# Macaron block: gated expert feed-forwards around segmented attention, over a sequence

A Trainium2 kernel in raw Bass, and a series of changes to it. Each change is traced through the code, then its result is given.

The kernel alternates feed-forward passes of 36 slots (`FC`) with attentions of 38 slots (`SLOTS`), and every compute engine runs the same `program` with its own part of each slot. PE writes products and scores into eight PSUM banks, ACT and Vector read them, Pool adds and splits, and `prep` and `finish` steps for the next norm run beside the main work through `beside`. SP loads weights through a ring of six staging slots and moves `x1` and `x3` to and from DRAM. Counted semaphores such as `hid_silu`, `exp_done`, `t_copied`, `stats_ready` and `side_used` order the engines, with counts built from the pass index `f`, the attention index `a`, the arguments `n` and `m` and the slot. Some orders also rest on the Trainium skill's PSUM page, which states that the Scalar, Vector and GpSimd queues are strict FIFO.

## The inputs

The reference program's inputs, by name, type and shape:

~~~text
L0_attn_seq: float32 [8, 256, 128]
L0_attn_g_norm: float32 [128]
L0_attn_W_qkv: float32 [128, 3072]
L0_attn_W_out: float32 [1024, 128]
L0_attn_pm: float32 [2, 16, 16, 64]
L0_ffn_shared_w1: float32 [512, 128]
L0_ffn_shared_w2: float32 [128, 512]
L0_ffn_experts_w1: float32 [8, 512, 128]
L0_ffn_experts_w2: float32 [8, 128, 512]
L0_ffn_gate_w: float32 [8, 128]
~~~

## The kernel

This version passes the check below. Parts that the changes do not touch are left out, as marked.

~~~python
from contextlib import ExitStack
import concourse.bass as bass
from concourse import mybir
F32 = mybir.dt.float32
F32R = mybir.dt.float32r
BF16 = mybir.dt.bfloat16
ALU = mybir.AluOpType
ACT = mybir.ActivationFunctionType
AX_X = mybir.AxisListType.X
P = 128
N = 512
NT = N // P
HEADS, DH, SEG, PM = 16, 64, 64, 16
HP = HEADS // 2
PAIRS = HP * NT
KEYS = P + PM
OWN = (0, P + 2 * PM)
PERSISTENT = slice(P, P + 2 * PM)
EXPERTS = 8
FE = 1 + EXPERTS
FJ = 4
FC = FE * FJ
LN_EPS = 1e-5
RMS_EPS = 2.0 ** -23
MASKED = -1e30
QK_COLS = 3 * DH
Q_AT = 2 * FE
K_AT = Q_AT + HP * QK_COLS // N
V_AT = K_AT + HP * QK_COLS // N
OUT_AT = V_AT + 2
BLOCKS = OUT_AT + 2
STAGES = 8
LAG = 3
ACT_HI, POOL_HI = (0, 3), (1, 2)
GATES_AT = 3
SR = 4
HR = 3
PR = 3
LEAD = 6
UNITS = 4 * HP
TAIL = LAG + 1
HEAD = 4
BEGUN = 6
T_LAG, AV_LAG = 2, 3
O_LAG = NT - 1 + AV_LAG
W_LAG = O_LAG + 3
ACT_NORMS = UNITS - LEAD
SLOTS = NT * (HP - 1) + W_LAG + 1
PREP = {"stats": 0, "variance": 1, "rstd": 5, "x_hat": 6, "x_hat_rest": 7, "transpose": 10, "split": 10,
        "logits": 14, "copy": 14, "compare": 15, "ties": 16, "rank": 16, "chosen": 17, "centre": 17,
        "tanh": 20, "gates": 20, "gates_t": 24, "gates_split": 24}
LATE = 34
ROWS = range(PREP["logits"])
PREP_END = PREP["gates_split"] + 1
FINISH = {"transpose": 0, "add": 0}
def macaron(nc, x_in, weights, gate_w, g_norm, pm_k, pm_v, rotary, x_out):
    groups = x_in.shape[0] - 1
    ctx = ExitStack()
    with ctx:
        def sb(name, shape, dt=F32):
            return ctx.enter_context(nc.sbuf_tensor(name, shape, dt))
        def sem(name):
            return ctx.enter_context(nc.semaphore(name))
# ... lines 64 to 119 left out
        bank = [ctx.enter_context(nc.psum_tensor(f"bank{i}", [P, N], F32)) for i in range(8)]
# ... lines 121 to 145 left out
        def w1(part, e, j):
            return part[:, 2 * e * N + j * P:2 * e * N + (j + 1) * P]
        def w2(part, e, j):
            return part[:, (2 * e + 1) * N + j * P:(2 * e + 1) * N + (j + 1) * P]
        def y_bank(e, f, role):
            odd = f % 2 if isinstance(f, int) else 1 - role // 2
            return bank[4 + (e + odd) % 2][:]
        def wait(eng, s, value):
            if not isinstance(value, int) or value > 0:
                eng.wait_ge(s, value)
        def wait_apart(eng, *waits):
            for s, v in waits:
                wait(eng, s, v)
            eng.sem_inc(passed, 1)
        def program(eng, ffn_slot, ffn, attention, prep, finish, start):
            start()
            def routing(slot):
                at = PREP["logits"] + 2 * slot
                return range(at, at + 2) if slot < 4 else range(PREP["gates_t"], PREP_END) if slot == 5 else range(0)
            prep(ROWS, role=0, n=0, r=0, m=0, src=x1, loads=1)
            def beside_lead_in(slot):
                prep(routing(slot), role=0, n=0, r=0, m=0, src=x1, loads=1)
            ffn(beside_lead_in, f=0, role=0, m=0, before=None, splits=True)
            for c in range(FC, FC + TAIL):
                ffn_slot(c, f=0, role=0)
            finish(None, role=0, m=3, count=0, g=0)
            prep(None, role=1, n=1, r=0, m=4, src=x2)
            def beside_first_attention(slot):
                prep(slot - 3, role=0, n=2, r=1, m=5, src=x1, loads=2)
            attention(a=0, m=4, beside=beside_first_attention, before=None, then=dict(f=1, role=0, m=5))
            with eng.Fori(0, groups - 1) as g:
                def beside_first_ffn(slot):
                    finish(slot - 4, role=1, m=10 * g + 8, count=g, g=g)
                    prep(slot - 7, role=2, n=3 * g + 3, r=2 * g + 2, m=10 * g + 9, src=x3)
                ffn(beside_first_ffn, f=2 * g + 1, role=0, m=10 * g + 5, before="attention", attentions=g + 1)
                def beside_second_ffn(slot):
                    finish(slot - 5, role=0, m=10 * g + 12, count=2 * g + 1, g=g)
                    prep(slot - 7, role=1, n=3 * g + 4, r=g + 1, m=10 * g + 13, src=x2)
                    prep(slot - 11, role=0, n=3 * g + 5, r=2 * g + 3, m=10 * g + 14, src=x1, loads=g + 3)
                ffn(beside_second_ffn, f=2 * g + 2, role=2, m=10 * g + 9, before=dict(f=2 * g + 1, role=0))
                def beside_attention(slot):
                    finish(slot - 4, role=2, m=10 * g + 17, count=2 * g + 2, g=g)
                attention(a=g + 1, m=10 * g + 13, beside=beside_attention, before=dict(f=2 * g + 2, role=2),
                          then=dict(f=2 * g + 3, role=0, m=10 * g + 14))
            g = groups - 1
            finish(None, role=1, m=10 * g + 8, count=g, g=g)
            prep(ROWS, role=2, n=3 * g + 3, r=2 * g + 2, m=10 * g + 9, src=x3)
            def beside_last_ffn(slot):
                prep(routing(slot), role=2, n=3 * g + 3, r=2 * g + 2, m=10 * g + 9, src=x3)
            ffn(beside_last_ffn, f=2 * g + 1, role=2, m=10 * g + 9, before=None, unused=HEAD)
            for c in range(FC, FC + TAIL):
                ffn_slot(c, f=2 * g + 1, role=2, unused=HEAD)
            finish(None, role=2, m=10 * g + 12, count=2 * g + 1, g=g)
        def steps_of(slot, schedule):
            slots = range(PREP_END) if slot is None else slot if isinstance(slot, range) else [slot]
            return [step for step, at in schedule.items() if at in slots]
        block = ctx.enter_context(nc.Block())
        @block.sync
        def _(sp):
            sp.sem_inc(st_out, 16)
            sp.dma_start(x1[:], x_in[0]).then_inc(ld_x, 16)
            sp.dma_start(gate_raw[:], gate_w).then_inc(ld_gate, 16)
            for b, blk in enumerate(split_order()):
                slot = b % (STAGES - 2)
                if b == blocks_before(1):
                    sp.dma_start(x_hat_stage(values), pm_v).then_inc(ld_pmv, 16)
                    for dst, src in ((g_col[:], g_norm), (pmk_sb[:], pm_k), (tables[:], rotary)):
                        sp.dma_start(dst, src).then_inc(ld_small, 16)
                if b >= STAGES - 2:
                    sp.wait_ge(split_lo, b - (STAGES - 2) + 1)
                sp.dma_start(stage(values, slot), weights[:, blk * N:(blk + 1) * N]).then_inc(ld_w[slot], 16)
            sp.wait_ge(side_used, 4)
            sp.dma_start(x1[:], x_in[1]).then_inc(ld_x, 16)
            with sp.Fori(0, groups - 1) as g:
                wait_apart(sp, (side_used, 10 * g + 13))
                sp.dma_start(x1[:], x_in[2:][g]).then_inc(ld_x, 16)
                wait_apart(sp, (side_used, 10 * g + 18))
                sp.dma_start(x_out[g], x3[:]).then_inc(st_out, 16)
            sp.wait_ge(side_used, 10 * (groups - 1) + 13)
            sp.dma_start(x_out[groups - 1], x3[:]).then_inc(st_out, 16)
            sp.wait_ge(st_out, 16 * (groups + 1))
            sp.wait_ge(ld_x, 16 * (groups + 1))
        @block.tensor
        def _(pe):
            def split3(out, lhs_hi, lhs_lo, rhs_hi, rhs_lo, start, stop):
                nc.tensor.matmul(out, lhs_hi, rhs_hi, start=start, stop=False)
                nc.tensor.matmul(out, lhs_hi, rhs_lo, start=False, stop=False)
                return nc.tensor.matmul(out, lhs_lo, rhs_hi, start=False, stop=stop)
            def start():
                pe.wait_ge(consts_pool, 1)
            def first_product(c, f, role, m, unused=0):
                if c == 0:
                    pe.wait_ge(side_used, m + 1)
                e, j = divmod(c, FJ)
                wait(pe, hid_silu, FC * f + unused + c - 3)
                split3(bank[c % 4][:], w1(w_hi, e, j), w1(w_lo, e, j), norm_hi[role][:],
                       norm_lo[role][:], True, True).then_inc(hid_made, 1)
            def spread_gates(e, f, role, m, attentions):
                if e == 1:
                    pe.wait_ge(side_used, m + 3)
                    if attentions is not None:
                        pe.wait_ge(yatt_copied, attentions)
                wait(pe, gcols_copied, EXPERTS * f + e - 1)
                nc.tensor.matmul(bank[6][:], pick[:, e - 1:e].broadcast_to([DH, P]),
                                 gates_t[role // 2][:], start=True, stop=True).then_inc(gcols_made, 1)
            def ffn_slot(c, f, role, m=None, begun=0, attentions=None, unused=0, splits=False):
                if splits and c < FC and c % FJ == 0:
                    pe.wait_ge(split_lo, blocks_before(c // FJ + 1))
                if FJ <= c < FC and c % FJ == GATES_AT:
                    spread_gates(c // FJ, f, role, m, attentions)
                if begun <= c < FC:
                    first_product(c, f, role, m, unused)
                if LAG <= c < FC + LAG:
                    d = c - LAG
                    e, j = divmod(d, FJ)
                    if j == 0:
                        wait(pe, y_used, FE * f + e - 1)
                    pe.wait_ge(hid_lo, FC * f + d + 1)
                    split3(y_bank(e, f, role), w2(w_hi, e, j), w2(w_lo, e, j), h_hi[:, d % HR, :],
                           h_lo[:, d % HR, :], j == 0, j == FJ - 1).then_inc(down_done, 1)
            def ffn(beside, f, role, m, before, attentions=None, unused=0, splits=False):
                for c in range(FC):
                    ffn_slot(c, f, role, m, BEGUN if before == "attention" else 0, attentions, unused, splits)
                    if isinstance(before, dict) and c < TAIL:
                        ffn_slot(FC + c, **before)
                    if beside:
                        beside(c)
            def attention(a, m, beside, before, then):
# ... lines 274 to 287 left out
                def project(w):
                    hp, j = divmod(w, 4)
                    if w >= 2:
                        pe.wait_ge(rot_mul, UNITS * a + w - 1)
                    at = (Q_AT, K_AT)[j // 2] * N + hp * QK_COLS + j % 2 * DH
                    parts = [x[:, at:at + P] for x in (w_hi, w_lo)]
                    split3(bank[w % 2][:], *parts, xh[:], xl[:], True, True).then_inc(proj_made, 1)
                def scores(s):
                    hp, p = divmod(s, NT)
                    if p == 0:
                        pe.wait_ge(q_ready, HP * a + hp + 1)
                        pe.wait_ge(k_ready, HP * a + hp + 1)
                    if s >= 2:
                        pe.wait_ge(exp_done, 2 * (PAIRS * a + s - 1))
                    else:
                        pe.wait_ge(v_copied, 2 * NT * a + 2 * NT)
                    out = bank[2 + s % 2][:, 0:2 * KEYS]
                    nc.tensor.matmul(out, ident_bf[:], mask_bf[:], start=True, stop=False)
                    nc.tensor.matmul(out, q_rot[hp % 2][:, p * P:(p + 1) * P],
                                     k_diag[hp % 2][:, p], start=False, stop=True).then_inc(s_made, 1)
                def transpose(s):
                    pe.wait_ge(p_ready, PAIRS * a + s + 1)
                    if s >= 1:
                        pe.wait_ge(t_copied, PAIRS * a + s)
                    for h in range(2):
                        nc.tensor.transpose(bank[4][:, h * P:(h + 1) * P], probs[s % PR][:, OWN[h]:OWN[h] + P], ident[:])
                    nc.tensor.transpose(bank[4][0:6 * PM, 2 * P:3 * P], pm_parts[:, s % 2, :].bitcast(F32),
                                        ident[:]).then_inc(t_made, 1)
                def weigh_values(s):
                    hp, p = divmod(s, NT)
# ... lines 318 to 329 left out
                def times_w_out(hp):
                    pe.wait_ge(o_lo, HP * a + hp + 1)
                    cols = slice(OUT_AT * N + hp * P, OUT_AT * N + (hp + 1) * P)
                    split3(bank[6][:], w_hi[:, cols], w_lo[:, cols], h_hi[:, hp % 2, :], h_lo[:, hp % 2, :],
                           hp == 0, hp == HP - 1).then_inc(wout_done, 1)
# ... lines 335 to 338 left out
                        project(v)
                    values_unit(v)
                    if before and v < TAIL:
                        ffn_slot(FC + v, **before)
                for s in range(SLOTS):
                    if s < PAIRS:
                        scores(s)
                    if s + LEAD < UNITS:
                        project(s + LEAD)
                    if 0 <= s - PAIRS < BEGUN:
                        first_product(s - PAIRS, **then)
                    if 0 <= s - T_LAG < PAIRS:
                        transpose(s - T_LAG)
                    if 0 <= s - AV_LAG < PAIRS:
                        weigh_values(s - AV_LAG)
                    if s >= W_LAG and (s - W_LAG) % NT == 0:
                        times_w_out((s - W_LAG) // NT)
                    beside(s)
            def prep(slot, role, n, r, m, src, loads=None):
                for step in steps_of(slot, PREP):
                    if step == "transpose":
                        pe.wait_ge(xhat_ready, n + 1)
                        wait(pe, side_used, m)
                        for t in range(NT):
                            last = nc.tensor.transpose(side[:, t * P:(t + 1) * P], x_hat[:, t, :], ident[:])
                        last.then_inc(side_made, 1)
                    if step == "logits" and role != 1:
                        pe.wait_ge(side_used, m + 1)
                        if isinstance(n, int):
                            pe.wait_ge(consts_dve, 1)
                        for t in range(NT):
                            rows = slice(t * P, (t + 1) * P)
                            last = split3(side[:, t * EXPERTS:(t + 1) * EXPERTS], norm_hi[role][:, rows],
                                          norm_lo[role][:, rows], gate_hi[:], gate_lo[:], True, True)
                        last.then_inc(side_made, 1)
                    if step == "gates_t" and role != 1:
                        pe.wait_ge(gates_ready, r + 1)
                        pe.wait_ge(side_used, m + 2)
                        for t in range(NT):
                            last = nc.tensor.transpose(side[0:EXPERTS, t * P:(t + 1) * P], gates[:, t, :], ident[:])
                        last.then_inc(side_made, 1)
            def finish(slot, role, m, count, g):
                for step in steps_of(slot, FINISH):
                    if step == "transpose":
                        if role == 1:
                            pe.wait_ge(yatt_copied, count + 1)
                        else:
                            pe.wait_ge(acc_added, EXPERTS * (count + 1))
                        pe.wait_ge(side_used, m)
                        for t in range(NT):
                            last = nc.tensor.transpose(side[:, t * P:(t + 1) * P], acc[:, t * P:(t + 1) * P], ident[:])
                        last.then_inc(side_made, 1)
            program(nc.tensor, ffn_slot, ffn, attention, prep, finish, start)
        @block.scalar
        def _(act):
            def split_block(b, blk):
                slot = b % (STAGES - 2)
                act.wait_ge(ld_w[slot], 16 * (b // (STAGES - 2) + 1))
                nc.scalar.activation(w_hi[:, blk * N:(blk + 1) * N], stage(values, slot), ACT.Copy).then_inc(split_hi, 1)
            order = split_order()
            def start():
                for b in range(blocks_before(1) + 1):
                    split_block(b, order[b])
                act.wait_ge(ld_gate, 16)
                nc.scalar.activation(gate_hi[:], gate_raw[:], ACT.Copy).then_inc(consts_act, 1)
                act.wait_ge(consts_pool, 2)
                nc.scalar.activation(pick[:], pick_raw[:], ACT.Copy)
                act.wait_ge(ld_small, 16 * 3)
            def silu(c, f, role, unused=0):
                act.wait_ge(hid_made, FC * f + (BEGUN if unused else 0) + c + 1)
                wait(act, hid_lo, FC * f + c - SR + 1)
                nc.scalar.activation(hidden[:, c % SR, :], bank[c % 4][:], ACT.Silu).then_inc(hid_silu, 1)
            def hidden_hi(d, f, unused=0):
                act.wait_ge(hid_silu, FC * f + unused + d + 1)
                nc.scalar.activation(h_hi[:, d % HR, :], hidden[:, d % SR, :], ACT.Copy).then_inc(hid_hi_act, 1)
            def ffn_slot(c, f, role, begun=0, unused=0):
                if begun <= c < FC:
                    silu(c, f, role, unused)
                d = c - 1
                if (1 if begun else 0) <= d < FC and d % FJ in ACT_HI:
                    wait(act, down_done, FC * f + d - HR + 1)
                    hidden_hi(d, f, unused)
                if FJ <= c < FC and c % FJ == GATES_AT:
                    e = c // FJ
                    act.wait_ge(gcols_made, EXPERTS * f + e)
                    wait(act, y_used, FE * f + e - 1)
                    nc.scalar.activation(gate_cols[e % 2], bank[6][:], ACT.Copy).then_inc(gcols_copied, 1)
            def ffn(beside, f, role, m, before, attentions=None, unused=0, splits=False):
                for c in range(FC):
                    if splits and split_at(c) is not None:
                        split_block(split_at(c), order[split_at(c)])
                    elif splits and c == LATE:
                        act.wait_ge(ld_pmv, 16)
                        nc.scalar.activation(pmv_sb[:], x_hat_stage(values), ACT.Copy).then_inc(consts_act, 1)
                    ffn_slot(c, f, role, HEAD if before == "attention" else 0, unused)
                    if isinstance(before, dict) and c < TAIL:
                        ffn_slot(FC + c, **before)
                    if beside:
                        beside(c)
                if role == 2 or splits:
                    nc.scalar.activation(warm[:], minus_half[:, 0:1], ACT.Exp)
            def attention(a, m, beside, before, then):
                for v in range(2 * NT):
                    if before and v < TAIL:
                        ffn_slot(FC + v, **before)
                    t, half = divmod(v, 2)
                    act.wait_ge(v_made, 2 * NT * a + v + 1)
                    nc.scalar.activation(values[:, t, half * N:(half + 1) * N], v_bank[v % 3][:],
                                         ACT.Copy).then_inc(v_copied, 1)
                def exps(s):
                    act.wait_ge(max_ready, PAIRS * a + s + 1)
                    if s >= PR:
                        act.wait_ge(t_made, PAIRS * a + s - PR + 1)
                    for h in range(2):
                        nc.scalar.activation(probs[s % PR][:, h * KEYS:(h + 1) * KEYS], bank[2 + s % 2][:, h * KEYS:(h + 1) * KEYS],
                                             ACT.Exp, bias=neg_max[:, s % 4, h:h + 1],
                                             accum_out=row_sum[:, s % 4, h:h + 1]).then_inc(exp_done, 1)
                def copy_transposed(s):
                    hp, p = divmod(s, NT)
                    act.wait_ge(t_made, PAIRS * a + s + 1)
                    if s >= 2:
                        act.wait_ge(av_done, PAIRS * a + s - 1)
                    nc.scalar.activation(pm_t[hp % 2][:, p * P:(p + 1) * P], bank[4][0:6 * PM, 2 * P:3 * P], ACT.Copy)
                    nc.scalar.activation(probs_t[:, s % 2, :], bank[4][:, 0:2 * P], ACT.Copy).then_inc(t_copied, 1)
                def copy_output(hp):
                    act.wait_ge(av_done, PAIRS * a + NT * (hp + 1))
                    if hp >= 1:
                        act.wait_ge(o_lo, HP * a + hp)
                    nc.scalar.activation(acc[:], bank[5][:], ACT.Copy).then_inc(o_raw, 1)
                def normalise_second(s):
                    act.wait_ge(inv_ready, PAIRS * a + s + 1)
                    part = probs[s % PR][:, KEYS:2 * KEYS]
                    nc.scalar.activation(part, part, ACT.Copy, scale=row_inv[:, s % 4, 1:2]).then_inc(norm_done_act, 1)
                for s in range(SLOTS):
                    if 0 <= s - 1 < ACT_NORMS:
                        normalise_second(s - 1)
                    if s < PAIRS:
                        exps(s)
                    if 0 <= s - T_LAG < PAIRS:
                        copy_transposed(s - T_LAG)
                    if s >= O_LAG and (s - O_LAG) % NT == 0 and (s - O_LAG) // NT < HP:
                        copy_output((s - O_LAG) // NT)
                    if 0 <= s - PAIRS < HEAD:
                        if s == PAIRS:
                            act.wait_ge(k_ready, HP * (a + 1))
                        silu(s - PAIRS, then["f"], then["role"])
                    if s == PAIRS + HEAD:
                        act.wait_ge(wout_done, HP * a + HP - 1)
                        hidden_hi(0, then["f"])
                    beside(s)
                act.wait_ge(wout_done, HP * (a + 1))
                nc.scalar.activation(acc[:], bank[6][:], ACT.Copy).then_inc(yatt_copied, 1)
            def prep(slot, role, n, r, m, src, loads=None):
                for step in steps_of(slot, PREP):
                    if step == "split":
                        act.wait_ge(side_made, m + 1)
                        scale = g_col[:, 0:1] if role == 1 else 1.0
                        nc.scalar.activation(norm_hi[role][:], side[:], ACT.Copy, scale=scale).then_inc(norm_hi_ready, 1)
                    if step == "tanh" and role != 1:
                        act.wait_ge(centred_ready, r + 1)
                        nc.scalar.activation(tanhs[:], centred[:], ACT.Tanh).then_inc(tanh_ready, 1)
                    if step == "gates_split" and role != 1:
                        act.wait_ge(side_made, m + 3)
                        nc.scalar.activation(gates_t[role // 2][0:EXPERTS, :], side[0:EXPERTS, :],
                                             ACT.Copy).then_inc(gates_hi_ready, 1)
            def finish(slot, role, m, count, g):
                pass
            program(nc.scalar, ffn_slot, ffn, attention, prep, finish, start)
        @block.vector
        def _(dve):
            order = split_order()
            def split_block(b, blk):
                slot = b % (STAGES - 2)
                dve.wait_ge(split_hi, b + 1)
                cols = slice(blk * N, (blk + 1) * N)
                nc.vector.tensor_tensor(w_lo[:, cols], stage(values, slot), w_hi[:, cols].bitcast(F32),
                                        ALU.subtract).then_inc(split_lo, 1)
            def start():
                for i in range(2):
                    nc.vector.memset(gates_t[i][:].bitcast(F32), 0.0)
                    nc.vector.memset(k_diag[i][:], 0.0)
            def split_gate():
                dve.wait_ge(consts_act, 1)
                nc.vector.tensor_tensor(gate_lo[:], gate_raw[:], gate_hi[:].bitcast(F32), ALU.subtract).then_inc(consts_dve, 1)
                dve.wait_ge(consts_pool, 3)
                dve.wait_ge(ld_small, 16 * 3)
            def split_persistent():
                dve.wait_ge(consts_act, 2)
                low = slice(4 * PM, 6 * PM)
                nc.vector.tensor_tensor(pmv_sb[low], x_hat_stage(values)[low], pmv_sb[low].bitcast(F32),
                                        ALU.subtract).then_inc(consts_dve, 1)
            def use_output(e, f, role):
                dve.wait_ge(down_done, FC * f + FJ * (e + 1))
                y = y_bank(e, f, role)
                if e == 0:
                    nc.vector.tensor_scalar(acc[:], y, 0.5, None, ALU.mult).then_inc(y_used, 1)
                else:
                    dve.wait_ge(gcols_copied, EXPERTS * f + e)
                    if e >= 3:
                        dve.wait_ge(acc_added, EXPERTS * f + e - 2)
                    nc.vector.tensor_tensor(gated[e % 2], y, gate_cols[e % 2], ALU.mult).then_inc(y_used, 1)
            def ffn_slot(c, f, role, unused=0):
                if c < FC:
                    dve.wait_ge(hid_silu, FC * f + unused + c + 1)
                    halves = FC // 2 * f + FJ // 2 * (c // FJ)
                    if c % FJ in ACT_HI:
                        extra = 1 if unused else 0
                        dve.wait_ge(hid_hi_act, halves + ACT_HI.index(c % FJ) + 1 + extra)
                    else:
                        dve.wait_ge(hid_hi_pool, halves + POOL_HI.index(c % FJ) + 1)
                    wait(dve, down_done, FC * f + c - HR + 1)
                    nc.vector.tensor_tensor(h_lo[:, c % HR, :], hidden[:, c % SR, :],
                                            h_hi[:, c % HR, :].bitcast(F32), ALU.subtract).then_inc(hid_lo, 1)
                if FJ - 1 + LAG <= c < FC + LAG and (c - LAG) % FJ == FJ - 1:
                    use_output((c - LAG) // FJ, f, role)
            def ffn(beside, f, role, m, before, attentions=None, unused=0, splits=False):
                if splits:
                    for b in range(blocks_before(1) + 1):
                        split_block(b, order[b])
                    split_gate()
                for c in range(FC):
                    if splits and split_at(c) is not None:
                        split_block(split_at(c), order[split_at(c)])
                    elif splits and c == LATE:
                        split_persistent()
                    ffn_slot(c, f, role, unused)
                    if isinstance(before, dict) and c < TAIL:
                        ffn_slot(FC + c, **before)
                    if beside:
                        beside(c)
            def attention(a, m, beside, before, then):
                def rotate(w):
                    hp, j = divmod(w, 4)
                    dve.wait_ge(proj_made, UNITS * a + w + 1)
                    if j == 0:
                        wait(dve, q_ready, HP * a + hp)
                    if j == 2:
                        wait(dve, k_ready, HP * a + hp)
                    table = tables[:, j:j + 1, :].broadcast_to([P, 2, N // 2])
                    nc.vector.tensor_tensor(hidden[:, j, :].rearrange("p (b n) -> p b n", b=2),
                                            bank[w % 2][:].rearrange("p (b n) -> p b n", b=2), table,
                                            ALU.mult).then_inc(rot_mul, 1)
                def find_max(s):
                    dve.wait_ge(s_made, PAIRS * a + s + 1)
                    nc.vector.tensor_reduce(neg_max[:, s % 4, :], bank[2 + s % 2][:, 0:2 * KEYS].rearrange(
                        "p (h k) -> p h k", h=2), AX_X, ALU.max, negate=True).then_inc(max_ready, 1)
                def invert_sums(s):
                    dve.wait_ge(exp_done, 2 * (PAIRS * a + s + 1))
                    nc.vector.reciprocal(row_inv[:, s % 4, :], row_sum[:, s % 4, :]).then_inc(inv_ready, 1)
                def normalise(s):
                    dve.wait_ge(inv_ready, PAIRS * a + s + 1)
                    for h in range(1 if s < ACT_NORMS else 2):
                        part = probs[s % PR][:, h * KEYS:(h + 1) * KEYS]
                        last = nc.vector.tensor_scalar(part, part, row_inv[:, s % 4, h:h + 1], None, ALU.mult)
                    last.then_inc(norm_done, 1)
                def persistent_parts(s):
                    return (probs[s % PR][:, PERSISTENT],
                            pm_parts[:, s % 2, :].rearrange("p (i k) -> p i k", i=3))
# ... lines 597 to 603 left out
                def persistent_lo(s):
                    raw, parts = persistent_parts(s)
                    dve.wait_ge(parts_hi, PAIRS * a + s + 1)
                    nc.vector.tensor_tensor(parts[:, 1, :], raw, parts[:, 0, :].bitcast(F32), ALU.subtract).then_inc(p_ready, 1)
                def output_low(hp):
                    dve.wait_ge(o_hi, HP * a + hp + 1)
                    nc.vector.tensor_tensor(h_lo[:, hp % 2, :], acc[:], h_hi[:, hp % 2, :].bitcast(F32),
                                            ALU.subtract).then_inc(o_lo, 1)
# ... lines 612 to 632 left out
                    beside(s)
            LINKS = 5
            def prep(slot, role, n, r, m, src, loads=None):
                for step in steps_of(slot, PREP):
                    if step == "stats":
                        if role == 0:
                            dve.wait_ge(ld_x, 16 * loads)
                        else:
                            dve.wait_ge(side_used, m)
                        wait(dve, stats_ready, n)
                        for t in range(NT):
                            last = nc.vector.bn_stats(stats[:, t, :], src[:, t, :])
                        last.then_inc(norm_self, 1)
                    if step == "variance":
                        wait_apart(dve, (norm_self, n + 1))
                        for t in range(NT):
                            last = nc.vector.bn_aggr(mean_vars[role % 2][:, t, :], stats[:, t, :])
                        last.then_inc(stats_ready, 1)
                    if step in ("x_hat", "x_hat_rest"):
                        if step == "x_hat":
# ... lines 653 to 656 left out
                        if step == "x_hat_rest":
                            last.then_inc(xhat_ready, 1)
                    if step == "split":
                        dve.wait_ge(norm_hi_ready, n + 1)
# ... lines 661 to 668 left out
                    def link(ins, done):
                        ins.then_inc(prep_self, 1)
                        dve.wait_ge(prep_self, LINKS * r + done)
# ... lines 672 to 703 left out
                        part = gates_t[role // 2]
                        nc.vector.tensor_tensor(part[32:32 + EXPERTS, :], side[0:EXPERTS, :],
                                                part[0:EXPERTS, :].bitcast(F32), ALU.subtract).then_inc(side_used, 1)
            def finish(slot, role, m, count, g):
                for step in steps_of(slot, FINISH):
                    if step == "add":
                        dve.wait_ge(side_made, m + 1)
                        old, new = ((x1, x2), (x2, x3), (x3, x3))[role]
                        if role == 1:
                            wait(dve, st_out, 16 * g + 16)
                        nc.vector.tensor_tensor(new[:], side[:].rearrange("p (t d) -> p t d", t=NT), old[:],
                                                ALU.add).then_inc(side_used, 1)
            program(nc.vector, ffn_slot, ffn, attention, prep, finish, start)
        @block.gpsimd
        def _(pool):
            done = [0]
            def link(ins):
                done[0] += 1
                ins.then_inc(pool_self, 1)
                pool.wait_ge(pool_self, done[0])
            def start():
                nc.gpsimd.memset(minus_half[:], -0.5)
                link(nc.gpsimd.memset(ident[:], 0.0))
                nc.gpsimd.affine_select(out=ident[:], in_=ident[:], compare_op=ALU.not_equal, fill=1.0, base=0,
                                        pattern=[[-1, P]], channel_multiplier=1).then_inc(consts_pool, 1)
                link(nc.gpsimd.memset(pick_raw[:], 0.0))
                link(nc.gpsimd.affine_select(out=pick_raw[:], in_=pick_raw[:], compare_op=ALU.not_equal, fill=1.0,
                                             base=0, pattern=[[-1, EXPERTS]], channel_multiplier=1))
                nc.gpsimd.affine_select(out=pick_raw[:], in_=pick_raw[:], compare_op=ALU.not_equal, fill=1.0,
                                        base=-32, pattern=[[-1, EXPERTS]], channel_multiplier=1).then_inc(consts_pool, 1)
                pool.wait_ge(consts_pool, 2)
            def later_constants():
                nc.gpsimd.memset(below[:], 1.0)
# ... lines 737 to 753 left out
                pool.sem_inc(consts_pool, 1)
                pool.wait_ge(ld_small, 16 * 3)
            def add_output(e, f):
                pool.wait_ge(y_used, FE * f + e + 1)
                if e >= 2:
                    pool.wait_ge(acc_added, EXPERTS * f + e - 1)
                nc.gpsimd.tensor_tensor(acc[:], acc[:], gated[e % 2], ALU.add).then_inc(acc_added, 1)
            def ffn_slot(c, f, role, unused=0):
                if c < FC and c % FJ in POOL_HI:
                    wait_apart(pool, (hid_silu, FC * f + unused + c + 1), (down_done, FC * f + c - HR + 1))
                    nc.gpsimd.tensor_scalar(h_hi[:, c % HR, :], hidden[:, c % SR, :], 1.0, 1.0,
                                            ALU.mult, ALU.mult).then_inc(hid_hi_pool, 1)
                d = c - LAG - 1
                if d >= 2 * FJ - 1 and d % FJ == FJ - 1:
                    add_output(d // FJ, f)
            def ffn(beside, f, role, m, before, attentions=None, unused=0, splits=False):
                if splits:
                    later_constants()
                if before == "attention":
                    pool.wait_ge(wout_done, HP * attentions)
                for c in range(FC):
                    ffn_slot(c, f, role, unused)
                    if isinstance(before, dict) and c < TAIL:
                        ffn_slot(FC + c, **before)
                    if beside:
                        beside(c)
            def attention(a, m, beside, before, then):
                def add_products(w):
                    hp, j = divmod(w, 4)
                    if j == 1:
                        pool.wait_ge(rot_mul, UNITS * a + w + 1)
                        if hp >= 2:
                            pool.wait_ge(s_made, PAIRS * a + NT * (hp - 1))
                        nc.gpsimd.tensor_tensor(q_rot[hp % 2], hidden[:, 0, :], hidden[:, 1, :],
                                                ALU.add).then_inc(q_ready, 1)
                    if j == 3:
                        pool.wait_ge(rot_mul, UNITS * a + w + 1)
                        if hp >= 2:
                            pool.wait_ge(s_made, PAIRS * a + NT * (hp - 1))
                        nc.gpsimd.tensor_tensor(hidden[:, 2, :], hidden[:, 2, :], hidden[:, 3, :],
                                                ALU.add).then_inc(k_added, 1)
                        wait_apart(pool, (k_added, HP * a + hp + 1))
                        for h in range(2):
                            nc.gpsimd.tensor_scalar(k_diag[hp % 2][:, :, OWN[h]:OWN[h] + P],
# ... lines 798 to 802 left out
                def output_hi(hp):
                    waits = [(o_raw, HP * a + hp + 1)]
                    if hp >= 2:
                        waits.append((wout_done, HP * a + hp - 1))
                    wait_apart(pool, *waits)
                    nc.gpsimd.tensor_scalar(h_hi[:, hp % 2, :], acc[:], 1.0, 1.0, ALU.mult, ALU.mult).then_inc(o_hi, 1)
                if before:
# ... lines 810 to 813 left out
                for s in range(SLOTS):
                    if s >= O_LAG and (s - O_LAG) % NT == 0 and (s - O_LAG) // NT < HP:
                        output_hi((s - O_LAG) // NT)
                    if s + LEAD < UNITS:
                        add_products(s + LEAD)
                    beside(s)
            def prep(slot, role, n, r, m, src, loads=None):
                for step in steps_of(slot, PREP):
                    if step == "rstd":
                        wait_apart(pool, (stats_ready, n + 1), (xhat_ready, n))
                        factor, term = (1 + RMS_EPS, LN_EPS * RMS_EPS) if role == 1 else (1.0, LN_EPS)
                        nc.gpsimd.tensor_scalar(rstd[:, 0, :], mean_vars[role % 2][:, :, 1], factor, term,
                                                ALU.mult, ALU.add).then_inc(rstd_self, 1)
                        wait_apart(pool, (rstd_self, n + 1))
                        nc.gpsimd.tensor_tensor(rstd[:, 1, :], rstd[:, 0, :], minus_half[:], ALU.pow).then_inc(rstd_ready, 1)
            def finish(slot, role, m, count, g):
                pass
            program(nc.gpsimd, ffn_slot, ffn, attention, prep, finish, start)
def stage(values, slot):
    return values[:, slot // 2, slot % 2 * N:(slot % 2 + 1) * N]
def x_hat_stage(values):
    return values[0:96, NT - 1, :].rearrange("p (h d) -> p h d", h=HP)
def blocks_before(experts):
    rest = BLOCKS - Q_AT
    experts = min(experts, FE)
    return 2 * experts + (rest * (experts - 1) + FE - 2) // (FE - 1)
def split_at(c):
    b = blocks_before((c + 1) // FJ + 1) + (c + 1) % FJ
    return b if b < blocks_before((c + 1) // FJ + 2) else None
def split_order():
    order = []
    for e in range(FE):
        order += [2 * e, 2 * e + 1]
        while len(order) < blocks_before(e + 1):
            order.append(Q_AT + len(order) - 2 * (e + 1))
    return order
def kernel(L0_attn_seq, L0_attn_g_norm, L0_attn_W_qkv, L0_attn_W_out, L0_attn_pm,
           L0_ffn_shared_w1, L0_ffn_shared_w2, L0_ffn_experts_w1, L0_ffn_experts_w2, L0_ffn_gate_w):
# ... lines 852 to 889 left out
    for name, a in ins.items():
        arrays[name] = np.ascontiguousarray(a)
        args.append(nc.dram_tensor(name, a.shape, mb.dt.from_np(a.dtype), kind="ExternalInput").ap())
    args.append(nc.dram_tensor("out", shape, mb.dt.float32, kind="ExternalOutput").ap())
# ... lines 894 to 898 left out
~~~

## The check

Each version is built for the chip and then run in the instruction-level simulator with its race detector on. The run must end, and the outputs must be finite and agree with the reference within bounds. A version can fail by a data race (a PSUM bank conflict among them), a semaphore race, a deadlock, NaN or inf, wrong values, a read of memory that it has not written, or a refusal by the build. The simulator fills memory that was never written with NaN and refuses most reads of bytes that still belong to an earlier tile.

## Change 1, to the kernel above

~~~diff
--- before.py
+++ after.py
@@ -29,7 +29,8 @@
 V_AT = K_AT + HP * QK_COLS // N
 OUT_AT = V_AT + 2
 BLOCKS = OUT_AT + 2
-STAGES = 8
+STAGES = 6
+AHEAD = 2
 LAG = 3
 ACT_HI, POOL_HI = (0, 3), (1, 2)
 GATES_AT = 3
@@ -41,6 +42,7 @@
 TAIL = LAG + 1
 HEAD = 4
 BEGUN = 6
+BEGUN_AT = (30,31,32,33,35,37)
 T_LAG, AV_LAG = 2, 3
 O_LAG = NT - 1 + AV_LAG
 W_LAG = O_LAG + 3
@@ -206,13 +208,13 @@
             sp.dma_start(x1[:], x_in[0]).then_inc(ld_x, 16)
             sp.dma_start(gate_raw[:], gate_w).then_inc(ld_gate, 16)
             for b, blk in enumerate(split_order()):
-                slot = b % (STAGES - 2)
+                slot = b % STAGES
                 if b == blocks_before(1):
-                    sp.dma_start(x_hat_stage(values), pm_v).then_inc(ld_pmv, 16)
+                    sp.dma_start(pmv_stage(values), pm_v).then_inc(ld_pmv, 16)
                     for dst, src in ((g_col[:], g_norm), (pmk_sb[:], pm_k), (tables[:], rotary)):
                         sp.dma_start(dst, src).then_inc(ld_small, 16)
-                if b >= STAGES - 2:
-                    sp.wait_ge(split_lo, b - (STAGES - 2) + 1)
+                if b >= STAGES:
+                    sp.wait_ge(split_lo, b - STAGES + 1)
                 sp.dma_start(stage(values, slot), weights[:, blk * N:(blk + 1) * N]).then_inc(ld_w[slot], 16)
             sp.wait_ge(side_used, 4)
             sp.dma_start(x1[:], x_in[1]).then_inc(ld_x, 16)
@@ -345,8 +347,8 @@
                         scores(s)
                     if s + LEAD < UNITS:
                         project(s + LEAD)
-                    if 0 <= s - PAIRS < BEGUN:
-                        first_product(s - PAIRS, **then)
+                    if s in BEGUN_AT:
+                        first_product(BEGUN_AT.index(s), **then)
                     if 0 <= s - T_LAG < PAIRS:
                         transpose(s - T_LAG)
                     if 0 <= s - AV_LAG < PAIRS:
@@ -354,8 +356,16 @@
                     if s >= W_LAG and (s - W_LAG) % NT == 0:
                         times_w_out((s - W_LAG) // NT)
                     beside(s)
+            def keep_busy(times):
+                for _ in range(times):
+                    nc.tensor.matmul(bank[6][:, 0:P], ident[:], ident[:], start=True, stop=True)
             def prep(slot, role, n, r, m, src, loads=None):
+                alone = slot is None or slot is ROWS
                 for step in steps_of(slot, PREP):
+                    if step == "stats" and alone:
+                        keep_busy(22 if isinstance(n, int) and n == 0 else 18)
+                    if step == "split" and alone:
+                        keep_busy(8 if isinstance(n, int) and n == 0 else 4)
                     if step == "transpose":
                         pe.wait_ge(xhat_ready, n + 1)
                         wait(pe, side_used, m)
@@ -392,12 +402,12 @@
         @block.scalar
         def _(act):
             def split_block(b, blk):
-                slot = b % (STAGES - 2)
-                act.wait_ge(ld_w[slot], 16 * (b // (STAGES - 2) + 1))
+                slot = b % STAGES
+                act.wait_ge(ld_w[slot], 16 * (b // STAGES + 1))
                 nc.scalar.activation(w_hi[:, blk * N:(blk + 1) * N], stage(values, slot), ACT.Copy).then_inc(split_hi, 1)
             order = split_order()
             def start():
-                for b in range(blocks_before(1) + 1):
+                for b in range(blocks_before(1) + AHEAD):
                     split_block(b, order[b])
                 act.wait_ge(ld_gate, 16)
                 nc.scalar.activation(gate_hi[:], gate_raw[:], ACT.Copy).then_inc(consts_act, 1)
@@ -429,7 +439,7 @@
                         split_block(split_at(c), order[split_at(c)])
                     elif splits and c == LATE:
                         act.wait_ge(ld_pmv, 16)
-                        nc.scalar.activation(pmv_sb[:], x_hat_stage(values), ACT.Copy).then_inc(consts_act, 1)
+                        nc.scalar.activation(pmv_sb[:], pmv_stage(values), ACT.Copy).then_inc(consts_act, 1)
                     ffn_slot(c, f, role, HEAD if before == "attention" else 0, unused)
                     if isinstance(before, dict) and c < TAIL:
                         ffn_slot(FC + c, **before)
@@ -508,7 +518,7 @@
         def _(dve):
             order = split_order()
             def split_block(b, blk):
-                slot = b % (STAGES - 2)
+                slot = b % STAGES
                 dve.wait_ge(split_hi, b + 1)
                 cols = slice(blk * N, (blk + 1) * N)
                 nc.vector.tensor_tensor(w_lo[:, cols], stage(values, slot), w_hi[:, cols].bitcast(F32),
@@ -525,7 +535,7 @@
             def split_persistent():
                 dve.wait_ge(consts_act, 2)
                 low = slice(4 * PM, 6 * PM)
-                nc.vector.tensor_tensor(pmv_sb[low], x_hat_stage(values)[low], pmv_sb[low].bitcast(F32),
+                nc.vector.tensor_tensor(pmv_sb[low], pmv_stage(values)[low], pmv_sb[low].bitcast(F32),
                                         ALU.subtract).then_inc(consts_dve, 1)
             def use_output(e, f, role):
                 dve.wait_ge(down_done, FC * f + FJ * (e + 1))
@@ -553,7 +563,7 @@
                     use_output((c - LAG) // FJ, f, role)
             def ffn(beside, f, role, m, before, attentions=None, unused=0, splits=False):
                 if splits:
-                    for b in range(blocks_before(1) + 1):
+                    for b in range(blocks_before(1) + AHEAD):
                         split_block(b, order[b])
                     split_gate()
                 for c in range(FC):
@@ -710,7 +720,7 @@
                         dve.wait_ge(side_made, m + 1)
                         old, new = ((x1, x2), (x2, x3), (x3, x3))[role]
                         if role == 1:
-                            wait(dve, st_out, 16 * g + 16)
+                            dve.wait_ge(st_out, 16 * g + 16)
                         nc.vector.tensor_tensor(new[:], side[:].rearrange("p (t d) -> p t d", t=NT), old[:],
                                                 ALU.add).then_inc(side_used, 1)
             program(nc.vector, ffn_slot, ffn, attention, prep, finish, start)
@@ -831,15 +841,16 @@
             program(nc.gpsimd, ffn_slot, ffn, attention, prep, finish, start)
 def stage(values, slot):
     return values[:, slot // 2, slot % 2 * N:(slot % 2 + 1) * N]
-def x_hat_stage(values):
+def pmv_stage(values):
     return values[0:96, NT - 1, :].rearrange("p (h d) -> p h d", h=HP)
 def blocks_before(experts):
     rest = BLOCKS - Q_AT
     experts = min(experts, FE)
     return 2 * experts + (rest * (experts - 1) + FE - 2) // (FE - 1)
 def split_at(c):
-    b = blocks_before((c + 1) // FJ + 1) + (c + 1) % FJ
-    return b if b < blocks_before((c + 1) // FJ + 2) else None
+    e, j = divmod(c + AHEAD, FJ)
+    b = blocks_before(e + 1) + j
+    return b if b < blocks_before(e + 2) else None
 def split_order():
     order = []
     for e in range(FE):
~~~

The change renames the stage count, splits weights one block further ahead, moves the early `first_product` calls to `BEGUN_AT`, and adds filler matmuls into `bank[6]`. Two things are to be checked: whether all reads of `bank[6]` have finished when `keep_busy` writes it, and whether `exps(30)` and `exps(31)` have read banks 2 and 3 before `first_product` overwrites them at slots 32 and 33.

ACT reads `bank[6]` in the gate copies, in the copies of `v_bank[2]` into `values` early in an attention, and in the copy that ends an attention. `alone` is true in three `prep` calls. The first comes straight after `start`, which waited for `ident`, before any of those reads. The second follows `finish(None, role=0, m=3, count=0, g=0)`, where PE waits `acc_added` for 8; the eighth add follows `use_output(8)`, which waited `gcols_copied` for 8. The third follows `finish(None, role=1, ...)`, where PE waits `yatt_copied` for `count + 1`, the last attention's copy. Every read is over each time.

Product 2 enters `bank[2]` in slot 32. In slot 31 `transpose(29)` waits `t_copied` for `PAIRS * a + 29`, given by `copy_transposed(28)`. ACT issues that in slot 30 after `exps(30)`, in a strict FIFO, and `exps(30)` had waited for `find_max(30)`. For product 3 in slot 33, `transpose(30)` in slot 32 waits for `copy_transposed(29)`, which stands behind `exps(31)`. Products 0 and 1 in slots 30 and 31 come after `scores(28)`, whose wait for the eighth `k_ready` covers all 32 rotations.

The splits stay complete: blocks 0 to 3 at the start, 4 to 27 once each through `split_at`.

Verdict: it passes the check.

Result: the version passed the check.

## Change 2, to the kernel above

~~~diff
--- before.py
+++ after.py
@@ -48,7 +48,7 @@
 SLOTS = NT * (HP - 1) + W_LAG + 1
 PREP = {"stats": 0, "variance": 1, "rstd": 5, "x_hat": 6, "x_hat_rest": 7, "transpose": 10, "split": 10,
         "logits": 14, "copy": 14, "compare": 15, "ties": 16, "rank": 16, "chosen": 17, "centre": 17,
-        "tanh": 20, "gates": 20, "gates_t": 24, "gates_split": 24}
+        "tanh": 18, "gates": 18, "gates_t": 22, "gates_split": 22}
 LATE = 34
 ROWS = range(PREP["logits"])
 PREP_END = PREP["gates_split"] + 1
~~~

The change moves the `tanh` and `gates` steps of `PREP` from 20 to 18 and the `gates_t` and `gates_split` steps from 24 to 22. Two things are to be checked: whether `routing` and every overlapped `prep` still run each step exactly once, and whether the waits on `tanh_ready`, `gates_ready` and `side_used` still order all engines without a cycle at the new slots.

`PREP_END` becomes 23 and `ROWS` stays `range(14)`. `routing` gives steps 14-15, 16-17, 18-19 and 20-21 in slots 0 to 3 and `range(22, 23)` in slot 5, so each step falls once. The overlapped calls reach step 22 in slot 25 of 38 in the first attention (`slot - 3`), and in slots 29 and 33 of 36 in the two looped passes (`slot - 7`, `slot - 11`).

`tanh` and `gates` still share a slot and `gates_t` still follows four slots later; only the gap from `centre` at 17 to `tanh` shrinks, from three slots to one. ACT in slot c then waits `centred_ready` from Vector's slot c - 1. In a pass, that Vector slot can need `hidden_hi(c - 1)`, which ACT issues in slot c ahead of `beside(c)`. In attention `beside(s)` likewise follows ACT's own work of slot s.

In the second looped pass PE takes `side` at counts `10 * g + 12` to `10 * g + 16`, in slots 5, 17, 21, 25 and 33, still ascending. These waits close no circle.

Verdict: it passes the check.

Result: the version passed the check.

## Change 3, on top of change 1

~~~diff
--- before.py
+++ after.py
@@ -42,7 +42,7 @@
 TAIL = LAG + 1
 HEAD = 4
 BEGUN = 6
-BEGUN_AT = (30,31,32,33,35,37)
+BEGUN_AT = (31,32,33,34,36,37)
 T_LAG, AV_LAG = 2, 3
 O_LAG = NT - 1 + AV_LAG
 W_LAG = O_LAG + 3
~~~

The change shifts four of the first five early `first_product` calls, and the fifth, one slot later each, giving slots 31, 32, 33, 34, 36 and 37. Two things are to be checked: whether `exps` has finished with `bank[2]` and `bank[3]` before products 2 and 3 are written, and whether the `hid_silu` waits of products 4 and 5 can be met without a cycle through ACT.

Products 2 and 3 fall in slots 33 and 34. `bank[2]` is last read by `find_max(30)` and `exps(30)`, `bank[3]` by `find_max(31)` and `exps(31)`. PE's `transpose(29)` in slot 31 waits for the `t_copied` of `copy_transposed(28)`. ACT issues that after `exps(30)` in slot 30, and its queue is strict FIFO. In slot 32 `transpose(30)` waits for `copy_transposed(29)`, which follows `exps(31)` in ACT slot 31. `max_ready` puts `find_max` ahead of each `exps`, so all four reads end before slot 33.

Products 4 and 5 in slots 36 and 37 wait `hid_silu` for `FC * f + 1` and `FC * f + 2`. `silu(0)` in ACT slot 32 needs `hid_made` from product 0, PE slot 31, and stands behind `copy_transposed(30)`, fed by PE slot 32. `silu(1)` in ACT slot 33 needs product 1, PE slot 32, and stands behind `copy_transposed(31)`, fed by PE slot 33. PE has issued all of this three slots before product 4. The tuple has six entries, which agrees with `BEGUN` and the `hid_made` counts.

Verdict: it passes the check.

Result: the version passed the check.

## Change 4, to the kernel above

~~~diff
--- before.py
+++ after.py
@@ -639,7 +639,6 @@
                             dve.wait_ge(ld_x, 16 * loads)
                         else:
                             dve.wait_ge(side_used, m)
-                        wait(dve, stats_ready, n)
                         for t in range(NT):
                             last = nc.vector.bn_stats(stats[:, t, :], src[:, t, :])
                         last.then_inc(norm_self, 1)
~~~

The change drops the wait on `stats_ready` that the Vector engine made before the `bn_stats` calls of each `prep`. Two things are to be checked: whether every `bn_aggr` read of `stats` from the previous norm is ordered before `bn_stats` rewrites that buffer, and whether the `norm_self` wait before `bn_aggr` still counts only the `bn_stats` calls of its own norm and earlier ones.

In `beside_second_ffn` norm `3 * g + 4` runs at `slot - 7`, so its `bn_aggr` reads of `stats` come in slot 8. Norm `3 * g + 5` runs at `slot - 11`, so its `bn_stats` rewrites `stats` in slot 11. Each Vector slot issues the `h_lo` subtraction before `beside`. The deepest proof in slot 11 is `down_done` for `FC * f + 9`: PE's product 8 waited `hid_lo` for `FC * f + 9`, the subtraction of slot 8. That instruction stands just ahead of the `bn_aggr` calls. `hid_silu` reaches back only to slot 7's subtraction, and the `ld_x` wait leads to the add of slot 5. No count reached in slot 11 covers the `bn_aggr` reads.

The `norm_self` wait stays sound: each norm adds one, and `bn_stats` of norm `3 * g + 5` is issued after the slot 8 wait.

The ops of slots 9 and 10 lie between, but the Trainium skill's Vector page calls the drain after each op a start-to-start gap and not a data-visibility fence. The simulator's race detector asks for a semaphore.

Verdict: it fails with a data race.

Result: the version failed with a data race.

~~~text
RaceCondition: Single-core race (core 0)
WRITE(stats) without proper synchronization with prior op READ(stats) which is DVE instruction #448, but this WRITE is only synchronized with DVE instructions through #447.
Prior Instruction I-6397 : DVE BNStatsAggregate out=[dt.float32@mean_var1_set:[[8, 128], [1, 2]]] in=[dt.float32@stats_set:[[24, 128], [1, 6]]] 
Current Instruction I-6433 : DVE BNStats wait:S[ld_x]>=R[DVE_tmp_6430] out=[dt.float32@stats_set:[[24, 128], [1, 6]]] in=[dt.float32@x1_set:[[512, 128], [1, 128]]] 
~~~

## Change 5, to the kernel above

~~~diff
--- before.py
+++ after.py
@@ -820,7 +820,7 @@
             def prep(slot, role, n, r, m, src, loads=None):
                 for step in steps_of(slot, PREP):
                     if step == "rstd":
-                        wait_apart(pool, (stats_ready, n + 1), (xhat_ready, n))
+                        wait_apart(pool, (stats_ready, n + 1))
                         factor, term = (1 + RMS_EPS, LN_EPS * RMS_EPS) if role == 1 else (1.0, LN_EPS)
                         nc.gpsimd.tensor_scalar(rstd[:, 0, :], mean_vars[role % 2][:, :, 1], factor, term,
                                                 ALU.mult, ALU.add).then_inc(rstd_self, 1)
~~~

The change drops the `xhat_ready` wait from Pool's `rstd` step, which then waits on `stats_ready` alone. Two things are to be checked: whether the `x_hat` and `x_hat_rest` reads of `rstd` for one norm finish before Pool rewrites it for the next when two `prep` calls overlap in `beside_second_ffn`, and whether `stats_ready` at `n + 1` implies those reads in the Vector engine's order.

In `beside_second_ffn` norm `3 * g + 4` runs at `slot - 7`: `x_hat` in slot 13 and `x_hat_rest` in slot 14, both reading `rstd`. Norm `3 * g + 5` runs at `slot - 11`: `bn_aggr` in slot 12, Pool's `rstd` step in slot 16. Pool then rewrites `rstd[:, 1, :]` with the `ALU.pow` instruction. Its newest other news from Vector is `add_output(2)` in Pool slot 15, which waited `y_used` for `FE * f + 3`. That count is given by `use_output(2)` in Vector slot 14, which stands before `beside(14)`. So the slot 13 reads are covered, while the `x_hat_rest` reads of slot 14 come after the proved point.

`stats_ready` at `n + 1` with n = `3 * g + 5` is raised by the `bn_aggr` of slot 12. Vector issues that one slot before `x_hat` and two before `x_hat_rest`, so the count says nothing of either. The `rstd_self` wait counts Pool's own instruction.

Pool and Vector are independent engines, so the `ALU.pow` write can land under the `x_hat_rest` reads and give norm `3 * g + 4` the scale of the next norm.

Verdict: it fails with a data race.

Result: the version failed with a data race.

~~~text
RaceCondition: Single-core race (core 0)
WRITE(rstd) without proper synchronization with prior op READ(rstd) which is DVE instruction #470, but this WRITE is only synchronized with DVE instructions through #469.
Prior Instruction I-6482 : DVE TensorScalarPtr out=[dt.float32@x_hat_set+256:[[512, 128], [1, 128]]] in=[dt.float32@x2_set+256:[[512, 128], [1, 128]], dt.float32@mean_var1_set+4:[[8, 128], [1, 1]], dt.float32@rstd_set+6:[[8, 128], [1, 1]]] op0=AluOpType.subtract reverse0=False op1=AluOpType.mult reverse1=False apply_transpose=False is_tensor_scalar_addr=False is_scalar_tensor_tensor=False is_tensor_tensor_scan=False negate_second_output=False 
[cut]
~~~
